# Graph network forward pass with MLPs over 6250 nodes and 206250 edges

A Trainium2 kernel in raw Bass, and a series of changes to it. Each change is traced through the code, then its result is given.

The kernel records one instruction list per engine in `Queue` objects; `do` and `dma` return a token of semaphore and count, and `wait` puts a token in front of a later instruction. In the first pass 13 tiles are built: VectorE makes one-hot rows, TensorE multiplies them into `ps` banks 0 to 3, ScalarE copies the edge counts into one of two buffers, and `spill` writes them to `AD`, while `agg1` and the `mlp1` steps work on earlier tiles. The second and third passes reload tiles into four buffers and run `agg2` and `agg3`, whose matmuls are interleaved by `sweep` with the segments of the generators `chain2` and `chain3`. `verdict` reduces the checks to a flag, and a non-zero flag makes every engine run the general path.

## The inputs

The reference program's inputs, by name, type and shape:

~~~text
x: float32 [6250, 64]
src: int32 [206250]
dst: int32 [206250]
L0_gnn_W1: float32 [64, 128]
L0_gnn_b1: float32 [128]
L0_gnn_W2: float32 [128, 128]
L0_gnn_b2: float32 [128]
L0_gnn_W3: float32 [128, 128]
L0_gnn_b3: float32 [128]
L0_gnn_W4: float32 [128, 64]
L0_gnn_b4: float32 [64]
L1_gnn_WM1: float32 [64, 128]
L1_gnn_bM1: float32 [128]
L1_gnn_WM2: float32 [128, 128]
L1_gnn_bM2: float32 [128]
L1_gnn_WM3: float32 [128, 64]
L1_gnn_bM3: float32 [64]
L1_gnn_WU1: float32 [128, 128]
L1_gnn_bU1: float32 [128]
L1_gnn_WU2: float32 [128, 128]
L1_gnn_bU2: float32 [128]
L1_gnn_WU3: float32 [128, 64]
L1_gnn_bU3: float32 [64]
~~~

## The kernel

This version passes the check below. Parts that the changes do not touch are left out, as marked.

~~~python
from contextlib import ExitStack
import numpy as np
import concourse.bass as bass
from concourse import mybir
ACT = mybir.ActivationFunctionType
ALU = mybir.AluOpType
AX = mybir.AxisListType
F32 = mybir.dt.float32
F16 = mybir.dt.float16
BF16 = mybir.dt.bfloat16
FP8 = mybir.dt.float8e4
I32 = mybir.dt.int32
U16 = mybir.dt.uint16
U8 = mybir.dt.uint8
N = 6250
E = 206250
NB = 49
TAIL = N - 128 * 48
EP, EC = 125, 1650
RUN = 110
NPV = EC // RUN
NG = 25
SLOT = 64
NT = 13
TILE_BYTES = NB * 512
EPS = 1e-5
HIGH_NIBBLES = -0x0F0F0F10
# ... lines 28 to 30 left out
def tile_groups(t):
    return [24] if t == 12 else [2 * t, 2 * t + 1]
def tile_windows(t):
    return 53 if t == 12 else 256
def tile_blocks(t):
    return [(48, 0, TAIL)] if t == 12 else [(4 * t + j, 128 * j, 128) for j in range(4)]
def group_pairs(g):
    return 53 if g == 24 else 128
# ... lines 39 to 52 left out
class Queue:
    def __init__(self, sem):
        self.sem = sem
        self.n = 0
        self.items = []
        self.seen = {}
    def wait(self, *tokens):
        for tok in tokens:
            if tok is None or tok[1] == 0:
                continue
            sem, v = tok
            if self.seen.get(id(sem), 0) < v:
                self.seen[id(sem)] = v
                self.items.append((None, sem, v))
    def do(self, f, *tokens, inc=True):
        self.wait(*tokens)
        if inc:
            self.n += 1
        self.items.append((f, self.sem if inc else None, 1))
        return (self.sem, self.n)
    def dma(self, f, line, *tokens):
        self.wait(*tokens)
        line.n += 16
        self.items.append((f, line.sem, 16))
        return (line.sem, line.n)
# ... lines 78 to 86 left out
    def __init__(self, sem):
        self.sem = sem
        self.n = 0
def general_path(nc, sem, at, d, ps, ID):
    NBLK, ROWS = NB * 128, NB * 128 + 128
    internal = lambda name, f, rows=NBLK: nc.dram_tensor(name, (rows, f), F32, kind="Internal").ap()
# ... lines 93 to 96 left out
    def new(name, shape, dt=F32):
        o = cur[0]
        cur[0] += (int(np.prod(shape[1:])) * mybir.dt.size(dt) + 31) // 32 * 32
        return at("g_" + name, o, shape, dt)
    SI = new("src", [EP, EC], I32)
    DI = new("dst", [EP, EC], I32)
    DF = new("dstf", [EP, EC])
    ZERO = new("zero", [128, 50 * 128])
    W = {}
# ... lines 106 to 108 left out
    ROW = {n: new("r" + n, [128, f]) for n, f in (("b2", 128), ("b4", 64), ("bM3", 64), ("bU3", 64))}
    COL = {n: new("c" + n, [128, 1]) for n in ("b1", "b3", "bM1", "bM2", "bU1", "bU2")}
    LT = new("lower", [128, 128])
    DUMP = new("dump", [128, 1])
    IT = new("it", [128, 129], I32)
    SC = new("sc", [128, 1], I32)
    DC = new("dc", [128, 1])
    DB = new("db", [128, 128])
    EQ = new("eq", [128, 128])
    EL = new("el", [128, 128])
    ND = new("nd", [128, 4])
    TI = new("ti", [128, 1], I32)
    GV = new("gv", [128, 128])
    CV = new("cv", [128, 128])
# ... lines 123 to 127 left out
    SM = new("sm", [128, 16])
# ... lines 129 to 152 left out
    def play(name, e):
        for count, mine, lines, sems, total, start in programs[name]:
# ... lines 155 to 160 left out
            def body(i):
                for k in mine:
                    eng, f, inc, key, _ = lines[k]
                    if k > 0:
                        pk, done = lines[k - 1][3], lines[k - 1][4]
                        e.wait_ge(sems[pk], i * total[pk] + (done + first[pk]))
                        if eng == "gpsimd" and inc == 16:
                            e.sem_inc(aside)
                    elif count > 1:
                        e.wait_ge(sems[lk], i * total[lk] + 1)
                    f(e, i).then_inc(sems[key], inc)
            if count == 1:
                body(0)
# ... lines 174 to 221 left out
    def layer(o, w, v, b, f=128):
        return [te(lambda e, i: e.matmul(ps[0:128, 0, 0:128], w, v, start=True, stop=True)),
                ac(lambda e, i: e.activation(o, ps[0:128, 0, 0:128], ACT.Relu, bias=b))]
    def last_layer(o, w, v, row, f):
        return [te(lambda e, i: e.matmul(ps[:, 1, 0:f], v, w, start=True, stop=True)),
                ve(lambda e, i: e.tensor_tensor(o, ps[:, 1, 0:f], row, op=ALU.add))]
    def turn(o, v, f):
        return [te(lambda e, i: e.matmul(ps[0:f, 2, 0:128], v, ID[:, :], start=True, stop=True)),
                ac(lambda e, i: e.activation(o, ps[0:f, 2, 0:128], ACT.Copy))]
# ... lines 231 to 285 left out
def build_gnn(nc, x, src, dst, W1, b1, W2, b2, W3, b3, W4, b4,
              WM1, bM1, WM2, bM2, WM3, bM3, WU1, bU1, WU2, bU2, WU3, bU3, out, dbg=None):
    ctx = ExitStack()
    sem = lambda name: ctx.enter_context(nc.semaphore(name))
    bc = lambda ap, shape: ap.to_broadcast(shape)
    top = [16512]
    def region(nbytes):
        at = top[0]
        top[0] += (nbytes + 31) // 32 * 32
        assert top[0] <= 229344, top[0]
        return at
    def at(name, offset, shape, dt):
        return nc.alloc_sbuf_tensor_at(name, shape, dt, offset=offset)
    def new(name, shape, dt):
        size = int(np.prod(shape[1:])) * mybir.dt.size(dt)
        return at(name, region(size), shape, dt)
    def area(start, size):
        cur = [start]
        def take(name, shape, dt):
            o = cur[0]
            cur[0] += (int(np.prod(shape[1:])) * mybir.dt.size(dt) + 31) // 32 * 32
            assert cur[0] <= start + size, (name, cur[0] - start, size)
            return at(name, o, shape, dt)
# ... lines 309 to 315 left out
    OHB = [at(f"ohb{i}", rOH + i * 46080, [128, 256, 32], I32) for i in range(2)]
    OHA = [at(f"oha{i}", rOH + i * 46080 + 32768, [128, 256, 13], I32) for i in range(2)]
# ... lines 318 to 320 left out
    XR = later("xr", [128, NB, 64], F32)
    def halved(name, offset, n):
        return (at(name, offset, [128, n], F32), at(name + "h", offset, [128, n], F16),
                at(name + "l", offset + 2 * n, [128, n], F16))
# ... lines 325 to 327 left out
    RHL, QHL = (later(n, [128, 2, 512], F16) for n in ("rhl", "qhl"))
    COL2 = later("cols2", [128, 52], F32)
    VT2 = later("vt2", [128, 49], F32)
    HH = later("hh", [128, 4, 128], F16)
    SC3 = {n: later(f"{n}3", [128, 128], F32) for n in ("wa", "wb", "wc", "sr", "sv")}
    SC3.update({n: later(f"{n}3", [128, 128], I32) for n in ("se", "si")})
    AV = {}
# ... lines 335 to 339 left out
    def counts(i, t):
        return AV[i, t == 12]
    def a8(i, t):
        return counts(i, t)[:].rearrange("p a w -> p (a w)").bitcast(FP8).rearrange("p (a n) -> p a n", a=NB)
    def own(i, t):
        if t == 12:
            return counts(i, t)[0:TAIL, 48, :], ID8[0:TAIL, 0:TAIL].bitcast(U16)
        flat = counts(i, t)[:].rearrange("p a w -> p (a w)")[:, 1024 * t:1024 * t + 1280]
        return (flat.rearrange("p (j x) -> p j x", x=320)[:, :, 0:64],
                bc(ID8[:, :].bitcast(U16).unsqueeze(1), [128, 4, 64]))
    def flat_tile(i, t):
        return counts(i, t)[:].rearrange("p a w -> p (a w)").bitcast(U8)
    early = area(rOH + 46080, 46080)
    DSTS = early("dsts", [EP, EC], I32)
    SRCS = early("srcs", [EP, EC], I32)
    TAB = early("tab", [EP, EC], I32)
    early = area(rA[0], TILE_BYTES)
    LOW = early("low", [EP, NPV, 256], BF16)
    GCUM = early("gcum", [EP, NPV, NG], BF16)
    GONE = early("gone", [EP, NPV, NG], BF16)
    IOT = early("iot", [128, 256], BF16)
    GIO = early("gio", [128, NG], F32)
    GII = early("gii", [128, NG], I32)
    PU = early("pu", [EP, NPV], I32)
    PG = early("pg", [EP, NPV], I32)
    PUF = early("puf", [EP, NPV], F32)
    PGF = early("pgf", [EP, NPV], F32)
    early = area(rA[1], TILE_BYTES)
    X0 = early("x0", [128, NB, 64], F32)
    HF = early("hf", [128, NB, 64], F32)
    ID = new("ident", [128, 128], F32)
    IDB = new("identb", [128, 128], BF16)
    IDH = new("identh", [128, 128], F16)
# ... lines 373 to 380 left out
    WUT, WUH, WUL = halved("wut", region(512), 128)
    WUZ, WZH, WZL = halved("wuz", region(512), 128)
# ... lines 383 to 385 left out
    COLS = new("cols", [128, 16], F32)
    DF = new("df", [128, NG, 2], F32)
    D16 = new("d16", [128, NG, 2], I32)
    IDX = new("idx", [128, NG, 2], I32)
    BASE = new("base", [128, NG, 2], F32)
    PTR = new("ptr", [128, NG, 2], I32)
    PTF = new("ptf", [128, 4], F32)
    CNT = new("cnt", [128, 4], F32)
    VAL = new("val", [128, NT], F32)
    BIA = new("bia", [128, 512], BF16)
    ONB = new("onb", [128, 128], BF16)
    ST = new("st", [128, NB, 6], F32)
    LN = new("ln", [128, 6, NB], F32)
    FLG = new("flg", [128, 8], F32)
    FLI = new("fli", [1, 1], I32)
    ONE = new("one", [128, 1], F32)
    rZ = region(3 * 2048)
    ZT, RT, VT = (at(n, rZ + 2048 * i, [128, 512], F32) for i, n in enumerate(("zt", "rt", "vt")))
    early = area(rZ, 3 * 2048)
    SC = {n: early(f"{n}1", [128, 128], F32) for n in ("wa", "wb", "wc")}
    SC.update({n: early(f"{n}1", [128, 128], I32) for n in ("se", "si")})
    SC["sr"] = early("sr1", [128, 128], F32)
    BP = [early(f"bp{i}", [128, 128], BF16) for i in range(3)]
    ZHL = at("zhl", rZ, [128, 2, 512], F16)
    UCA = new("uca", [128, 8], F32)
    early = area(rZ + 2 * 2048, 2048)
    SV = SC["sv"] = early("sv", [128, 128], F32)
# ... lines 413 to 415 left out
    RB = [gat(f"rb{i}", [128, 4, RUN], I32) for i in range(2)]
    REC = [gat(f"rec{i}", [128, 4, SLOT], I32) for i in range(2)]
    FL = gat("fl", [128, 256], I32)
    FP = gat("fp", [128, 256], I32)
    FX = gat("fx", [128, 256], I32)
    FB = gat("fb", [128, 256], I32)
    FK = gat("fk", [128, 256], BF16)
    TF = [gat(f"tf{i}", [128, 4, 256], BF16) for i in range(2)]
    RM = gat("rm", [128, 4, RUN], BF16)
    gat = area(rG, gsize)
    ACC = gat("acc", [128, 1568], I32)
    rQ1 = rG + 6272
    Q1 = gat("q1", [128, 512], F32)
    OT = [gat(f"ot{i}", [128, 4, 64], F32) for i in range(2)]
    HN = gat("hn", [128, 4, 64], F32)
    ZC = gat("zc", [128, 512], F32)
    ONES = gat("ones", [128, 128], F32)
# ... lines 433 to 435 left out
    ps = ctx.enter_context(nc.psum_tensor("ps", [128, 8, 512], F32))
    psb = lambda: ps[:, 6, :].bitcast(BF16).rearrange("p (k w) -> p k w", k=4)
    tabD = nc.dram_tensor("tabD", (E, 1), I32, kind="Internal").ap()
    AD = nc.dram_tensor("AD", (NT, 128, TILE_BYTES), U8, kind="Internal").ap()
    S = Queue(sem("sp"))
    P = Queue(sem("pool"))
    V = Queue(sem("dve"))
    A = Queue(sem("act"))
    T = Queue(sem("pe"))
    line = lambda name: Line(sem("d_" + name))
    def pool(f, *tokens):
        return P.do(f, (P.sem, P.n), *tokens)
    ld = {}
    def load(q, name, dst_ap, src_ap, *tok):
        ld[name] = q.dma(lambda e: e.dma_start(dst_ap, src_ap), line(name), *tok)
# ... lines 451 to 453 left out
    def load_x(k):
        a = slice(12 * k, 12 * k + 12)
        load(S, f"x{k}", X0[:, a, :], x[128 * a.start:128 * a.stop, :].rearrange("(a p) f -> p a f", p=128))
        if k == 3:
            load(S, "x4", X0[0:TAIL, 48, :], x[6144:N, :], t_x0z)
    load_x(0)
    load_x(1)
    CI = {n: i for i, n in enumerate(["b1", "b3", "bM1", "bM2", "bU1", "bU2"])}
    col = lambda n: COLS[:, CI[n]:CI[n] + 1]
    PHALF = COLS[:, 6:7]
    S3C = COLS[:, 7:8]
    S2C = COLS[:, 8:9]
    UC = COLS[:, 9:10]
    C520 = COLS[0:64, 10:11]
    SIXTEEN = COLS[:, 12:13]
    EXPECT = COLS[:, 13:14]
    IOTI = RT[:, 0:256].bitcast(I32)
# ... lines 471 to 475 left out
    IDI = VT[:, 0:128].bitcast(I32)
# ... lines 477 to 481 left out
    DFI = VT[:, 128:178].bitcast(I32)
# ... lines 483 to 503 left out
    V.do(lambda e: e.tensor_tensor(GONE[:, :, :], bc(GIO[0:EP, :].unsqueeze(1), [EP, NPV, NG]),
                                   bc(PGF[:, :].unsqueeze(2), [EP, NPV, NG]), op=ALU.is_equal))
    V.wait(t_iot)
    C = ps[:, 7, 0:50].rearrange("p (r g) -> p r g", r=2)
    for j in range(NPV):
# ... lines 509 to 541 left out
    def refine(s):
# ... lines 543 to 545 left out
        flat = lambda b: b[:].rearrange("p g r -> p (g r)")[0:n, 2 * g0:2 * g0 + m]
        V.wait(*t_r[s], t_df)
        for c in range(m):
            a = t_rm[s] = V.do(lambda e, c=c: e.tensor_scalar(RM[0:n, c, :], RB[s % 2][0:n, c, :], flat(DF)[:, c:c + 1], None,
# ... lines 550 to 579 left out
    def high_digit(s):
        t = ORDER1[s]
        n, m = group_pairs(tile_groups(t)[0]), 2 * len(tile_groups(t))
        t_fld[s] = A.do(lambda e: e.activation(FK[0:n, 0:64 * m], FX[0:n, 0:64 * m], ACT.Relu, bias=SIXTEEN[0:n, :],
                                               scale=-1.0, accum_out=VAL[0:n, t:t + 1]), t_fx[s], t_tr.get(s - 1), t_cst)
    def transposes(s):
        t = ORDER1[s]
        last = None
        T.wait(t_fld[s], t_fb[s], t_tf.get(s - 1), t_idb, t_mlp_v.get("bank6"))
        fb = FB[:, :].bitcast(BF16).rearrange("p (c two) -> p c two", two=2)
        fp = FP[:, :].bitcast(BF16).rearrange("p (c two) -> p c two", two=2)
# ... lines 591 to 598 left out
    def take_fields(s):
        w = tile_windows(ORDER1[s])
        A.do(lambda e: e.activation(TF[s % 2][:, 0:2, 0:w], psb()[:, 0:2, 0:w], ACT.Copy), t_tr[s], t_oh.get(s - 2))
        yield
        t_tf[s] = t_tf["bank6"] = A.do(lambda e: e.activation(TF[s % 2][:, 2:4, 0:w], psb()[:, 2:4, 0:w], ACT.Copy,
                                                              scale=PHALF), t_cst)
    def onehots(s):
        w = tile_windows(ORDER1[s])
        tf = TF[s % 2]
        V.wait(t_tf[s], t_bld.get(s - 2), *t_tabD)
        for k in range(32):
            V.do(lambda e, k=k: e.scalar_tensor_tensor(OHB[s % 2][:, 0:w, k], tf[:, 0, 0:w], 2.0 + k / 16.0,
# ... lines 611 to 628 left out
    def build_unit(s, u):
        t = ORDER1[s]
        a, ns = units(t)[u]
        pair = unit_no[0] % 2
        unit_no[0] += 1
        T.wait(t_oh[s], t_bk.get(pair))
        w = a
        for h, n in enumerate(ns):
            for c in range(n):
                last = (h == len(ns) - 1 or ns[1] == 0) and c == n - 1
                tok = T.do(lambda e, w=w, h=h, c=c: e.matmul(
                    ps[:, 2 * pair + h, 49 * c:49 * c + 49], OHB[s % 2][:, w, :].bitcast(FP8),
                    OHA[s % 2][:, w, :].bitcast(FP8)[:, 0:NB], start=True, stop=True), inc=last)
                w += 1
        t_bld[s] = tok
        buf = counts(s % 2, t)
        A.wait(tok, t_c, tk.get("h1") if s else None)
        if ns[0] == ns[1]:
            n = ns[0]
            t_bk[pair] = A.do(lambda e: e.activation(
                buf[:, :, a:a + 2 * n].rearrange("p a (h w) -> p h w a", h=2),
                ps[:, 2 * pair:2 * pair + 2, 0:49 * n].rearrange("p h (w a) -> p h w a", a=NB), ACT.Copy))
        else:
            o = a
            for h, n in enumerate(ns):
                if n:
                    t_bk[pair] = A.do(lambda e, o=o, h=h, n=n: e.activation(
                        buf[:, :, o:o + n].rearrange("p a w -> p w a"),
                        ps[:, 2 * pair + h, 0:49 * n].rearrange("p (w a) -> p w a", a=NB), ACT.Copy))
                o += n
        t_ev[s] = t_bk[pair]
    t_own = {}
    def add_own(s):
        v, one = own(s % 2, ORDER1[s])
        t_own[s] = V.do(lambda e: e.tensor_tensor(v, v, one, op=ALU.add), t_ev[s], t_id8)
# ... lines 664 to 673 left out
    def norm_stats(blocks):
        for a in blocks:
            tk["st"] = V.do(lambda e, a=a: e.bn_stats(ST[:, a, :], X0[:, a, :]), ld[f"x{a // 12}"])
# ... lines 677 to 703 left out
    def norm_low(a, b):
        tk["h1"] = pool(lambda e: e.tensor_tensor(H1[:, a:b, 64:128], HF[:, a:b, :], H1[:, a:b, 0:64],
                                                  op=ALU.subtract), norm_apply.high)
    def absolute(dst_ap, src_ap, *tok):
        return V.do(lambda e: e.tensor_scalar(dst_ap.bitcast(I32), src_ap.bitcast(I32), 0x7FFFFFFF, None,
                                              op0=ALU.bitwise_and), *tok)
# ... lines 710 to 723 left out
    def weight_steps():
        WA, WB, WC, SR = (SC[n] for n in ("wa", "wb", "wc", "sr"))
# ... lines 726 to 802 left out
    def weight_steps3():
        yield from halves("wu1", WUT, WUH, WUL, None, None, 64, 8.0, 2.0 ** -12, ld["wuh"], ld["wuhb"], ld["bU1"])
        yield from halves("wuz", WUZ, WZH, WZL, None, S3C, 64, 4160.0, 1.0, tk["s3c"], ld["wuz"], ld["wuzb"])
        yield from results("wu1", col("bU1"), "wu1", "wuz")
        yield from halves("wu2", WU2T, WU2H, WU2L, WU2X, lay["wu1"]["back"], 128, 32768.0, 1.0, ld["wu2"], ld["bU2"])
        yield from results("wu2", col("bU2"), "wu2")
        yield from halves("wu3", WU3T, WU3H, WU3L, WU3X, lay["wu2"]["back"], 128, None, 1.0, ld["wu3"])
# ... lines 810 to 813 left out
    bounds = {v: c2() for v in (4160.0, 8.0, 32768.0)}
    def halves(name, w, high, low, extra, row, rows, bound, unit, *tokens):
        n = w.shape[1]
        o = lay[name] = {k: c2() for k in (("unit", "bound") if bound is not None else ("unit",))}
        pw, pb = ps[:, 3, 0:n], ps[:, 3, 256:257]
        x, y = SC3["wa"][:, 0:n], SC3["wb"][:, 0:n]
        V.wait((V.sem, V.n), *tokens)
        if row is None:
            a = absolute(y, w[:, :])
# ... lines 823 to 848 left out
    def results(name, bias, *layers):
# ... lines 850 to 865 left out
        tk[name] = V.do(lambda e: e.scalar_tensor_tensor(o["bias"], bias, 2048.0, cs["sr"], op0=ALU.mult, op1=ALU.mult))
        V.wait(tk[name])
        yield
    t_mlp_v = {}
    t_agg, t_zt = {}, {}
    t_h2 = {}
    def agg1(s):
# ... lines 873 to 878 left out
        order = [blk for blk in range(NB) if blk not in mine] + mine
        def one(k, i):
            tok = T.do(lambda e: e.matmul(z, H1[:, i, :], v[:, i, :], start=(k == 0), stop=(k == NB - 1)),
                       t_ev[s], t_zt.get(s - 2), tk["w2s"] if s else None, tk["h1"], t_own[s] if i in mine else None,
                       inc=(k == NB - 1))
            if k == NB - 1:
                t_agg[s] = tok
        for k, i in enumerate(order):
            steps.append(lambda k=k, i=i: one(k, i))
        return steps
    def mlp1_take(s):
        n = 2 * tile_windows(ORDER1[s])
        t_zt[s] = A.do(lambda e: e.activation(ZT[:, 0:n], ps[:, 4 + s % 2, 0:n], ACT.Copy), t_agg[s], t_mlp_v.get(("w1", s - 1)),
                        tk["w2s"])
    def mlp1_a(s):
        n = 2 * tile_windows(ORDER1[s])
        t_mlp_v["w1", s] = T.do(lambda e: e.matmul(ps[:, 6, 0:n], W1S[:, :], ZT[:, 0:n], start=True, stop=True),
                                t_zt[s], tk["w1s"], t_tf.get("bank6"), tk["w2s"])
        t_mlp_v["bank6"] = t_mlp_v["r", s] = A.do(lambda e: e.activation(RT[:, 0:n], ps[:, 6, 0:n], ACT.Relu, bias=col("b1")),
                               t_mlp_v["w1", s], t_mlp_v.get(("w2", s - 1)), ld["b1"])
    def mlp1_b(s):
        t = ORDER1[s]
        bl = tile_blocks(t)
        m, w = bl[0][2], 128 * len(bl)
        T.do(lambda e: e.matmul(ps[0:m, 7, 0:w], ONB[:, 0:m], BIA[:, 0:w], start=True, stop=False),
             t_mlp_v.get(("lo", s - 1)), tk["w2s"], t_onb, t_idx, inc=False)
        for k, (blk, c0, _) in enumerate(bl):
            tok = T.do(lambda e, c0=c0, last=(k == len(bl) - 1): e.matmul(
                ps[0:m, 7, c0:c0 + 128], RT[:, c0:c0 + m], W2S[:, :], start=False, stop=last), t_mlp_v["r", s])
        t_mlp_v["w2", s] = tok
        b0, nb = bl[0][0], len(bl)
        v3 = ps[0:m, 7, 0:w].rearrange("p (b f) -> p b f", f=128)
        t_mlp_v["hi", s] = A.do(lambda e: e.activation(H2[0:m, b0:b0 + nb, 0:128], v3, ACT.Relu), t_mlp_v["w2", s])
    def mlp1_lo(s):
        t = ORDER1[s]
        bl = tile_blocks(t)
        m, nb, b0 = bl[0][2], len(bl), bl[0][0]
        v3 = ps[0:m, 7, 0:128 * nb].rearrange("p (b f) -> p b f", f=128)
        t_h2[t] = t_mlp_v["lo", s] = V.do(lambda e: e.scalar_tensor_tensor(
            H2[0:m, b0:b0 + nb, 128:256], v3, 0.0, H2[0:m, b0:b0 + nb, 0:128],
            op0=ALU.max, op1=ALU.subtract), t_mlp_v["hi", s])
# ... lines 920 to 922 left out
    spans = lambda t: (tile_blocks(t)[0][0], len(tile_blocks(t)), tile_blocks(t)[0][2])
    def reload(order, i, key, *tokens):
        t = order[i]
        nb = NB * 2 * tile_windows(t)
        b = buf2(i) if key == 2 else buf3(i)
        t_ld[key, i] = S.dma(lambda e: e.dma_start(flat_tile(b, t), AD[t, :, 0:nb]), l_a[b], t_spill[t], *tokens)
    def buf2(i):
        return (i + 1) % 4
    def buf3(i):
        return buf2(12 - i % 4)
    def agg2(i):
        t = ORDER2[i]
        n = 2 * tile_windows(t)
        v = a8(buf2(i), t)
        z = ps[:, i % 2, 0:n]
        steps = []
        def one(blk, half, first, last):
            tok = T.do(lambda e: e.matmul(z, H2[:, blk, 128 * half:128 * half + 128], v[:, blk, :], start=first, stop=last),
                       t_ld.get((2, i)), m2.get(("zt", i - 2)), t_h2[12 if blk == 48 else blk // 4], t_own[L], inc=last)
            if last:
                t_z2[i] = tok
        for blk in range(NB):
            for half in range(2):
                steps.append(lambda blk=blk, half=half: one(blk, half, blk + half == 0, blk + half == NB))
        return steps
    def check_tile(i):
        t = ORDER2[i]
        flat = counts(buf2(i), t)[:].rearrange("p a w -> p (a w)")
        if t == 12:
            parts = [(ACC[:, :].bitcast(U16)[:, 0:NB * 53], flat)]
        else:
            parts = [(ACC[:, :], flat.bitcast(I32)[:, 1568 * k:1568 * k + 1568]) for k in range(4)]
        for acc, part in parts:
            yield
            t_or[i] = t_or["last"] = V.do(lambda e, acc=acc, part=part: e.tensor_tensor(acc, acc, part, op=ALU.bitwise_or),
                                          t_or["last"], t_ld.get((2, i)), t_own[L])
    def parts_of(f, high, low, *tokens):
        h = A.do(lambda e: e.activation(high, f, ACT.Copy, scale=2.0 ** -11), *tokens)
        return h, V.do(lambda e: e.scalar_tensor_tensor(low, high, -2048.0, f, op0=ALU.mult, op1=ALU.add), h)
    def relu_parts(m_, key, i, F, HL, bank, n, name, tok, *free):
        o = lay[name]
        r = A.do(lambda e: e.activation(F[:, 0:n], ps[:, bank, 0:n], ACT.Relu, bias=o["bias"], scale=o["scale"]),
                 tok, tk[name], *free)
        m_[key, i] = r
        return parts_of(F[:, 0:n], HL[:, 0, 0:n], HL[:, 1, 0:n], r)
    def products(bank, n, high, low, extra, HL, name, t_high, t_low, *tokens):
        T.wait(t_high, *tokens, tk[name])
        T.do(lambda e: e.matmul(ps[:, bank, 0:n], high[:, :], HL[:, 0, 0:n], start=True, stop=False), inc=False)
        T.do(lambda e: e.matmul(ps[:, bank, 0:n], low[:, :], HL[:, 0, 0:n], start=False, stop=False), inc=False)
        return T.do(lambda e: e.matmul(ps[:, bank, 0:n], extra[:, :], HL[:, 1, 0:n], start=False, stop=True), t_low)
    def node_products(bank, bl, high, low, extra, HL, name, t_high, t_low, *tokens):
        T.wait(t_high, *tokens, tk[name])
        m = bl[0][2]
        for k, (_, c0, _) in enumerate(bl):
            for j, (part, w) in enumerate(((0, high), (0, low), (1, extra))):
                last = k == len(bl) - 1 and j == 2
                tok = T.do(lambda e, k=k, c0=c0, j=j, part=part, w=w: e.matmul(
                    ps[0:m, bank, 64 * k:64 * k + 64], HL[:, part, c0:c0 + m], w[:, :], start=(j == 0), stop=(j == 2)), t_low if j == 2 else None, inc=last)
        return tok
    def chain2(i):
        t = ORDER2[i]
        n = 2 * tile_windows(t)
        b0, nb, m = spans(t)
        bl = tile_blocks(t)
        cols = slice(128 * b0, 128 * b0 + n)
        b64 = lambda bank: ps[0:m, bank, 0:64 * nb].rearrange("p (b f) -> p b f", f=64)
        z = ps[:, i % 2, 0:n]
        m2["zt", i] = A.do(lambda e: e.activation(ZC[:, 0:n], z, ACT.Copy, scale=2048.0), t_z2[i], m2.get(("zl", i - 1)),
                           t_tr[NT - 1])
        zh, zl = m2["zh", i], m2["zl", i] = parts_of(ZC[:, 0:n], ZHL[:, 0, 0:n], ZHL[:, 1, 0:n], m2["zt", i], m2.get(("a", i - 1)), t_mlp_v["w1", NT - 1])
        yield
        m2["a", i] = products(6, n, W3H, W3L, W3X, ZHL, "w3", zh, zl, m2.get(("v3", i - 1)), t_mlp_v["r", NT - 1])
        rh, rl = relu_parts(m2, "r", i, RT, RHL, 6, n, "w3", m2["a", i], m2.get(("e", i - 1)), t_mlp_v["w2", NT - 1])
        yield
        b = node_products(7, bl, W4H, W4L, W4X, RHL, "w4", rh, rl, m2.get(("q2", i - 1)), t_mlp_v["lo", NT - 1])
        x2 = V.do(lambda e: e.scalar_tensor_tensor(XR[0:m, b0:b0 + nb, :], b64(7), lay["w4"]["unit"][0:m, :],
                                                   XR[0:m, b0:b0 + nb, :], op0=ALU.mult, op1=ALU.add), b, tk["xr"])
        for k in range(nb):
            st = V.do(lambda e, k=k: e.bn_stats(ST[0:m, b0 + k, :], XR[0:m, b0 + k, :]), x2)
        sl = slice(b0, b0 + nb)
        L = lambda j: LN[0:m, j, sl]
        V.do(lambda e: e.tensor_tensor(L(0), ST[0:m, sl, 1], ST[0:m, sl, 4], op=ALU.add), st)
        d = V.do(lambda e: e.tensor_tensor(L(1), ST[0:m, sl, 1], ST[0:m, sl, 4], op=ALU.subtract))
        q = V.do(lambda e: e.tensor_tensor(L(2), ST[0:m, sl, 2], ST[0:m, sl, 5], op=ALU.add))
        d = V.do(lambda e: e.scalar_tensor_tensor(L(1), L(1), 0.25, L(1), op0=ALU.mult, op1=ALU.mult), d)
        q = V.do(lambda e: e.scalar_tensor_tensor(L(2), L(2), 1.0 / 64, L(1), op0=ALU.mult, op1=ALU.add), d, q)
        q = V.do(lambda e: e.tensor_scalar(L(2), L(2), EPS, None, op0=ALU.add), q)
        box = [q]
        for _ in rsqrt_steps(V, L(3), L(2), L(1), box):
            pass
        q = box[0]
        yield
# ... lines 1015 to 1020 left out
        hi = A.do(lambda e: e.activation(HH[0:m, 0:nb, 0:64], HN[0:m, 0:nb, :], ACT.Copy), h)
        lo = V.do(lambda e: e.tensor_tensor(HH[0:m, 0:nb, 64:128], HN[0:m, 0:nb, :], HH[0:m, 0:nb, 0:64],
                                            op=ALU.subtract), hi)
        yield
        for k, (blk, c0, mm) in enumerate(bl):
            m2["tr", i] = T.do(lambda e, k=k, c0=c0: e.matmul(ps[:, 5, c0:c0 + m], HH[0:m, k, :], IDH[0:m, 0:m],
                                                              start=True, stop=True), lo, m2.get(("h2t", i - 1)))
        t_h2t[t] = m2["h2t", i] = A.do(lambda e: e.activation(H2T[:, cols], ps[:, 5, 0:n], ACT.Copy, scale=512.0), m2["tr", i])
        t_xb[t] = pool(lambda e: e.tensor_tensor(XR[0:m, b0:b0 + nb, :], XR[0:m, b0:b0 + nb, :],
                                                 bc(BU3R[0:m, :].unsqueeze(1), [m, nb, 64]), op=ALU.add), h, ld["bu3"])
        yield
        T.do(lambda e: e.matmul(ps[:, 6, 0:n], WM1H[:, :], H2T[:, cols], start=True, stop=False),
             m2["h2t", i], tk["wm1"], m2["r", i], inc=False)
        c = T.do(lambda e: e.matmul(ps[:, 6, 0:n], WM1L[:, :], H2T[:, cols], start=False, stop=True))
        q1h, m2["q1lo", i] = relu_parts(m2, "q1", i, Q1, QHL, 6, n, "wm1", c, m2.get(("d", i - 1)))
        yield
        d = m2["d", i] = products(7, n, WM2H, WM2L, WM2X, QHL, "wm2", q1h, m2["q1lo", i], x2)
        q2h, m2["q2lo", i] = relu_parts(m2, "q2", i, RT, RHL, 7, n, "wm2", d, b)
        yield
        m2["e", i] = node_products(6, bl, WM3H, WM3L, WM3X, RHL, "wm3", q2h, m2["q2lo", i], m2["q1", i])
        v3 = VT[0:m, 0:64 * nb].rearrange("p (b f) -> p b f", f=64)
        m2["v3", i] = V.do(lambda e: e.scalar_tensor_tensor(v3, b64(6), 2.0 ** -3, bc(BM3R[0:m, :].unsqueeze(1), [m, nb, 64]),
                                                            op0=ALU.mult, op1=ALU.add), m2["e", i], m2.get(("lo", i - 1)))
        _, m2["lo", i] = parts_of(v3, H3[0:m, sl, 0:64], H3[0:m, sl, 64:128], m2["v3", i], t_h3z)
        t_h3[t] = m2["lo", i]
    m3, t_z3, t_out = {}, {}, {}
    t_apart = {}
    def take_own(i):
        t = ORDER3[i]
        v, one = own(buf3(i), t)
        t_apart[i] = V.do(lambda e: e.tensor_tensor(v, v, one, op=ALU.subtract), t_ld.get((3, i)),
                          t_z2[12 - i] if i < 4 else None, t_id8)
    def agg3(i):
        t = ORDER3[i]
        n = 2 * tile_windows(t)
        v = a8(buf3(i), t)
        z = ps[:, (i + 1) % 4, 0:n]
        steps = []
        order = [blk for tt in ORDER2 for blk, _, _ in tile_blocks(tt)]
        def one(k, blk):
            tok = T.do(lambda e: e.matmul(z, H3[:, blk, :], v[:, blk, :], start=(k == 0), stop=(k == NB - 1)),
                       t_ld.get((3, i)), m3.get(("zt", i - 4)), t_h3[12 if blk == 48 else blk // 4],
                       m2["zt", NT - 1 if i >= 3 else NT - 2], t_apart[i], inc=(k == NB - 1))
            if k == NB - 1:
                t_z3[i] = tok
        for k, blk in enumerate(order):
            steps.append(lambda k=k, blk=blk: one(k, blk))
        return steps
    def chain3(i):
        t = ORDER3[i]
        n = 2 * tile_windows(t)
        b0, nb, m = spans(t)
        bl = tile_blocks(t)
        cols = slice(128 * b0, 128 * b0 + n)
        T.do(lambda e: e.matmul(ps[:, 5, 0:n], WUH[:, :], H2T[:, cols], start=True, stop=False),
             t_h2t[t], tk["wu1"], m3.get(("h", i - 1)), m2["h2t", NT - 1], inc=False)
        q = T.do(lambda e: e.matmul(ps[:, 5, 0:n], WUL[:, :], H2T[:, cols], start=False, stop=True))
        m3["h", i] = A.do(lambda e: e.activation(Q1[:, 0:n], ps[:, 5, 0:n], ACT.Identity, bias=lay["wu1"]["bias"],
                                                 scale=lay["wu1"]["scale"]), q, m3.get(("qlo", i - 1)), m2["q1lo", NT - 1])
        z = ps[:, (i + 1) % 4, 0:n]
        z2 = ZHL[:].rearrange("p h n -> p (h n)")
        q = A.do(lambda e: e.activation(ZC[0:64, 0:n], z[64:128, :], ACT.Copy), t_z3[i],
                 m3.get(("zt", i - 1)), m2["zl", NT - 1])
        m3["zt", i] = V.do(lambda e: e.scalar_tensor_tensor(VT[0:64, 0:n], z[0:64, :], 2048.0, ZC[0:64, 0:n], op0=ALU.mult,
                                                            op1=ALU.add), q,
                           m3.get(("zl", i - 1)), m2["lo", NT - 1])
        _, m3["zl", i] = parts_of(VT[0:64, 0:n], z2[0:64, 0:n], z2[64:128, 0:n], m3["zt", i], m3.get(("a", i - 1)),
                               m2["a", NT - 1])
        yield
        T.do(lambda e: e.matmul(ps[:, 6, 0:n], WZH[:, :], z2[:, 0:n], start=True, stop=False),
             m3["zl", i], tk["wu1"], m3.get(("o", i - 1)), m2["v3", NT - 1], inc=False)
        m3["a", i] = T.do(lambda e: e.matmul(ps[:, 6, 0:n], WZL[:, :], z2[:, 0:n], start=False, stop=True))
        f = RT[:, 0:n]
        m3["r", i] = V.do(lambda e: e.scalar_tensor_tensor(f, ps[:, 6, 0:n], lay["wuz"]["scale"], Q1[:, 0:n], op0=ALU.mult,
                                                           op1=ALU.add), m3["a", i], m3["h", i], m2["q2lo", NT - 1])
        r = A.do(lambda e: e.activation(f, f, ACT.Relu), m3["r", i])
        rh, rl = parts_of(f, RHL[:, 0, 0:n], RHL[:, 1, 0:n], r, m3.get(("b", i - 1)), m2["e", NT - 1])
        yield
        m3["b", i] = products(7, n, WU2H, WU2L, WU2X, RHL, "wu2", rh, rl, m3.get(("q", i - 1)), m2["q2", NT - 1])
        qh, m3["qlo", i] = relu_parts(m3, "q", i, Q1, QHL, 7, n, "wu2", m3["b", i], m3.get(("c", i - 1)), m2["d", NT - 1])
        yield
        m3["c", i] = node_products(6, bl, WU3H, WU3L, WU3X, QHL, "wu3", qh, m3["qlo", i], m3["r", i])
        m3["o", i] = V.do(lambda e: e.scalar_tensor_tensor(
            OT[i % 2][0:m, 0:nb, :], ps[0:m, 6, 0:64 * nb].rearrange("p (b f) -> p b f", f=64), lay["wu3"]["unit"][0:m, :],
            XR[0:m, b0:b0 + nb, :], op0=ALU.mult, op1=ALU.add), m3["c", i], t_xb[t], t_out.get(i - 2))
        rows = out[128 * b0:128 * b0 + n, :]
        t_out[i] = S.dma(lambda e: e.dma_start(rows.rearrange("(b p) f -> p b f", p=m), OT[i % 2][0:m, 0:nb, :]),
                         l_ot[i % 2], m3["o", i])
    t_xb = {}
    def take(gen, n):
        for _ in range(n):
            next(gen, None)
    gather_runs(0)
    S.wait(*t_r[0])
    load_x(2)
    load_x(3)
# ... lines 1117 to 1176 left out
    for _ in take_fields(1):
        pass
    take(oh, 3)
    take(weights, 1)
# ... lines 1181 to 1184 left out
    take(apply, 4)
    norm_low(24, NB)
    take(weights, 1)
    take(oh, 26)
    L = NT - 1
    w2 = iter(())
    AT_U = {0: (7, 2, 3, 5), 1: (4, 6, 7, 9)}
    for s in range(NT):
        if s >= 1:
            add_own(s - 1)
            spill(s - 1)
        agg = agg1(s - 1) if s >= 1 else []
        nu = len(units(ORDER1[s]))
        oh = onehots(s + 1) if s + 1 < NT else iter(())
        tfs = iter(())
        done = 0
        at_u = AT_U.get(s, (2, 6, 7, 9))
        for u in range(13):
            if u < nu:
                build_unit(s, u)
            if u == 0 and s >= 2:
                mlp1_take(s - 2)
            while done < len(agg) * (u + 1) // 13:
                agg[done]()
                done += 1
            if s >= 2:
                if u == 2:
                    mlp1_a(s - 2)
                if u == 5:
                    mlp1_b(s - 2)
                if u == 8:
                    mlp1_lo(s - 2)
            if s + 2 < NT:
                if u == at_u[0] and s + 3 < NT:
# ... lines 1219 to 1247 left out
        if 1 <= s < L:
            A.wait(t_agg[s - 1], t_spill[ORDER1[s - 1]])
    add_own(L)
    spill(L)
# ... lines 1252 to 1258 left out
    t_h3z = pool(lambda e: e.memset(H3[96:128, 48, :], 0.0), t_agg[L])
    def expectation():
        a = V.do(lambda e: e.tensor_scalar(SRC2[:, :], SRC2[:, :], 9, None, op0=ALU.logical_shift_right), ld["src2"])
        yield
        tk["exp"] = A.do(lambda e: e.activation(SRC2[:, :], SRC2[:, :], ACT.Copy, accum_out=EXPECT[0:EP, :]), a, t_cst)
    def sweep(nsteps, agg, parts):
        for p in range(nsteps):
            for f in parts.get(p, ()):
                f()
            agg[p]()
    def put(frac, f):
        parts.setdefault(min(n - 1, int(frac * n)), []).append(f)
    def spread(gen, *fracs):
        for fr in fracs:
            put(fr, lambda: next(gen, None))
        return gen
    for i in range(NT):
        agg = agg2(i)
        n = len(agg)
        parts = {}
        if i == 0:
            spread(w2, *(k / n for k in range(n)))
            for j, at_n in ((L - 1, 0.02), (L, 0.2)):
                if j == L:
                    put(at_n - 0.03, lambda: mlp1_take(L))
                put(at_n, lambda j=j: mlp1_a(j))
                put(at_n + 0.08, lambda j=j: mlp1_b(j))
                put(at_n + 0.12, lambda j=j: mlp1_lo(j))
        elif ORDER2[i] == 12:
            ch = spread(chain2(i - 1), 0.0, 0.5)
        elif ORDER2[i - 1] == 12:
            spread(ch, 0.0, 0.24, 0.34, 0.39, 0.49, 0.60)
            spread(chain2(i - 1), 0.40, 0.66, 0.71, 0.86, 0.90, 0.92, 0.95, 0.99)
        else:
            spread(chain2(i - 1), 0.0, 0.11, 0.23, 0.42, 0.52, 0.57, 0.68, 0.80)
        if i == 1:
            spread(expectation(), 0.48, 0.92)
        if i == 5:
            w3 = weight_steps3()
        if i >= 5:
            spread(w3, *(0.83 + 0.01 * k for k in range(12)))
        orc = check_tile(i)
        spread(orc, *((0.0, 0.25, 0.40, 0.61, 0.73) if ORDER2[i - 1] == 12 else (0.0, 0.005, 0.43, 0.575, 0.81)))
        sweep(n, agg, parts)
        for _ in orc:
            pass
        for _ in w2:
            pass
        if i + 4 < NT:
            reload(ORDER2, i + 4, 2, t_z2[i], t_or[i])
    def verdict():
        w = 1568
        a = t_or["last"]
        while w > 49:
            w //= 2
            a = V.do(lambda e, w=w: e.tensor_tensor(ACC[:, 0:w], ACC[:, 0:w], ACC[:, w:2 * w], op=ALU.bitwise_or), a)
        yield
        a = V.do(lambda e: e.tensor_scalar(ACC[:, 0:49], ACC[:, 0:49], HIGH_NIBBLES, None, op0=ALU.bitwise_and), a)
        b = V.do(lambda e: e.tensor_reduce(FLG[:, 0:1], VAL[:, :], axis=AX.X, op=ALU.add))
        V.do(lambda e: e.tensor_tensor(FLG[:, 0:1], FLG[:, 0:1], EXPECT, op=ALU.add), b, tk["exp"])
        yield
        a = V.do(lambda e: e.tensor_scalar(VT2[:, :], ACC[:, 0:49], 0.0, None, op0=ALU.not_equal), a)
        yield
        a = V.do(lambda e: e.tensor_reduce(FLG[:, 1:2], VT2[:, :], axis=AX.X, op=ALU.add), a)
        a = T.do(lambda e: e.matmul(ps[0:1, 4, 0:2], ONE[:, :], FLG[:, 0:2], start=True, stop=True), a, t_cst)
        yield
        a = V.do(lambda e: e.tensor_scalar(FLG[0:1, 2:3], ps[0:1, 4, 0:1], 16.0 * E, None, op0=ALU.not_equal), a)
        verdict.tok = V.do(lambda e: e.tensor_tensor(FLI[0:1, 0:1], ps[0:1, 4, 1:2], FLG[0:1, 2:3], op=ALU.add), a)
    for _ in w3:
        pass
    judge = verdict()
    for i in range(NT):
        agg = agg3(i)
        parts = {}
        if i == 0:
            first = agg
            continue
        if i == 1:
            for k in range(3):
                take_own(k)
            agg = first[:-4] + agg[:-4] + first[-4:] + agg[-4:]
        n = len(agg)
        if 1 < i < NT - 1:
            put(0.9, lambda i=i: take_own(i + 1))
        if i == 1:
            spread(chain2(NT - 1), 0.0, 0.10, 0.22, 0.40, 0.50, 0.55, 0.66, 0.77)
        elif i == 2:
            spread(chain3(0), 0.0, 0.22, 0.45, 0.68)
            ch = spread(chain3(1), 0.6, 0.85)
        elif i == 3:
            spread(ch, 0.0, 0.22)
            spread(chain3(2), 0.2, 0.4, 0.62, 0.85)
        else:
            spread(chain3(i - 1), 0.0, 0.24, 0.5, 0.76)
        if i > 2:
            spread(judge, 0.8)
        sweep(n, agg, parts)
        for k in (0, 1) if i == 1 else (i,):
            if k + 4 < NT:
                reload(ORDER3, k + 4, 3, t_z3[k], t_or["last"])
    for _ in chain3(NT - 1):
        pass
    for i in range(NT - 2, NT):
        S.wait(t_out[i])
    t_flag = verdict.tok
    S.wait(t_flag)
    if dbg is not None:
        for name, ap_fn, toks in (("H2", lambda: H2[:].rearrange("p a f -> p (a f)"), []),
                                  ("VAL", lambda: VAL[:, :], [t_fld[L]]),
                                  ("ACC", lambda: ACC[:, :], [t_or["last"]])):
            if name in dbg:
                S.wait(S.dma(lambda e, name=name, ap_fn=ap_fn: e.dma_start(dbg[name], ap_fn()), line("dbg" + name), *toks))
    for t, tok in t_spill.items():
        S.wait(tok)
    for q in (P, V, A, T):
        q.wait(t_flag)
    G = general_path(nc, sem, at, dict(
        x=x, src=src, dst=dst, W1=W1, b1=b1, W2=W2, b2=b2, W3=W3, b3=b3, W4=W4, b4=b4, WM1=WM1, bM1=bM1, WM2=WM2,
        bM2=bM2, WM3=WM3, bM3=bM3, WU1=WU1, bU1=bU1, WU2=WU2, bU2=bU2, WU3=WU3, bU3=bU3, out=out),
        ps, ID)
    def run(name, q, e):
        q.play(e)
        bad = e.alloc_register(f"bad_{name}")
        e.reg_load(bad, FLI[0:1, 0:1])
        with e.If_ne(bad, 0):
            G(name, e)
    with nc.Block() as block:
        @block.sync
        def _(e):
            run("sync", S, e)
        @block.gpsimd
        def _(e):
            run("gpsimd", P, e)
        @block.vector
        def _(e):
            run("vector", V, e)
        @block.scalar
        def _(e):
            run("scalar", A, e)
        @block.tensor
        def _(e):
            run("tensor", T, e)
    ctx.close()
_INS = ['x', 'src', 'dst',
# ... lines 1403 to 1405 left out
_OUTS = [((6250, 64), 'float32')]
def kernel(**inputs):
# ... lines 1408 to 1413 left out
    for name in _INS:
        a = _np.ascontiguousarray(inputs[name])
        arrays[f"in_{name}_dram"] = a
        args.append(nc.dram_tensor(f"in_{name}_dram", a.shape, _mybir.dt.from_np(a.dtype), kind="ExternalInput").ap())
    for i, (shape, dtype) in enumerate(_OUTS):
        dt = _mybir.dt.from_np(_np.dtype(dtype))
        args.append(nc.dram_tensor(f"out_{i}_dram", shape, dt, kind="ExternalOutput").ap())
# ... lines 1421 to 1425 left out
~~~

## The check

Each version is built for the chip and then run in the instruction-level simulator with its race detector on. The run must end, and the outputs must be finite and agree with the reference within bounds. A version can fail by a data race (a PSUM bank conflict among them), a semaphore race, a deadlock, NaN or inf, wrong values, a read of memory that it has not written, or a refusal by the build. The simulator fills memory that was never written with NaN and refuses most reads of bytes that still belong to an earlier tile.

## Change 1, to the kernel above

~~~diff
--- before.py
+++ after.py
@@ -958,7 +958,7 @@
                                           t_or["last"], t_ld.get((2, i)), t_own[L])
     def parts_of(f, high, low, *tokens):
         h = A.do(lambda e: e.activation(high, f, ACT.Copy, scale=2.0 ** -11), *tokens)
-        return h, V.do(lambda e: e.scalar_tensor_tensor(low, high, -2048.0, f, op0=ALU.mult, op1=ALU.add), h)
+        return V.do(lambda e: e.scalar_tensor_tensor(low, high, -2048.0, f, op0=ALU.mult, op1=ALU.add), h)
     def relu_parts(m_, key, i, F, HL, bank, n, name, tok, *free):
         o = lay[name]
         r = A.do(lambda e: e.activation(F[:, 0:n], ps[:, bank, 0:n], ACT.Relu, bias=o["bias"], scale=o["scale"]),
@@ -989,12 +989,12 @@
         z = ps[:, i % 2, 0:n]
         m2["zt", i] = A.do(lambda e: e.activation(ZC[:, 0:n], z, ACT.Copy, scale=2048.0), t_z2[i], m2.get(("zl", i - 1)),
                            t_tr[NT - 1])
-        zh, zl = m2["zh", i], m2["zl", i] = parts_of(ZC[:, 0:n], ZHL[:, 0, 0:n], ZHL[:, 1, 0:n], m2["zt", i], m2.get(("a", i - 1)), t_mlp_v["w1", NT - 1])
-        yield
-        m2["a", i] = products(6, n, W3H, W3L, W3X, ZHL, "w3", zh, zl, m2.get(("v3", i - 1)), t_mlp_v["r", NT - 1])
-        rh, rl = relu_parts(m2, "r", i, RT, RHL, 6, n, "w3", m2["a", i], m2.get(("e", i - 1)), t_mlp_v["w2", NT - 1])
-        yield
-        b = node_products(7, bl, W4H, W4L, W4X, RHL, "w4", rh, rl, m2.get(("q2", i - 1)), t_mlp_v["lo", NT - 1])
+        m2["zl", i] = zl = parts_of(ZC[:, 0:n], ZHL[:, 0, 0:n], ZHL[:, 1, 0:n], m2["zt", i], m2.get(("a", i - 1)), t_mlp_v["w1", NT - 1])
+        yield
+        m2["a", i] = products(6, n, W3H, W3L, W3X, ZHL, "w3", zl, m2.get(("v3", i - 1)), t_mlp_v["r", NT - 1])
+        lo = relu_parts(m2, "r", i, RT, RHL, 6, n, "w3", m2["a", i], m2.get(("e", i - 1)), t_mlp_v["w2", NT - 1])
+        yield
+        b = node_products(7, bl, W4H, W4L, W4X, RHL, "w4", lo, m2.get(("q2", i - 1)), t_mlp_v["lo", NT - 1])
         x2 = V.do(lambda e: e.scalar_tensor_tensor(XR[0:m, b0:b0 + nb, :], b64(7), lay["w4"]["unit"][0:m, :],
                                                    XR[0:m, b0:b0 + nb, :], op0=ALU.mult, op1=ALU.add), b, tk["xr"])
         for k in range(nb):
@@ -1032,16 +1032,16 @@
         T.do(lambda e: e.matmul(ps[:, 6, 0:n], WM1H[:, :], H2T[:, cols], start=True, stop=False),
              m2["h2t", i], tk["wm1"], m2["r", i], inc=False)
         c = T.do(lambda e: e.matmul(ps[:, 6, 0:n], WM1L[:, :], H2T[:, cols], start=False, stop=True))
-        q1h, m2["q1lo", i] = relu_parts(m2, "q1", i, Q1, QHL, 6, n, "wm1", c, m2.get(("d", i - 1)))
-        yield
-        d = m2["d", i] = products(7, n, WM2H, WM2L, WM2X, QHL, "wm2", q1h, m2["q1lo", i], x2)
-        q2h, m2["q2lo", i] = relu_parts(m2, "q2", i, RT, RHL, 7, n, "wm2", d, b)
-        yield
-        m2["e", i] = node_products(6, bl, WM3H, WM3L, WM3X, RHL, "wm3", q2h, m2["q2lo", i], m2["q1", i])
+        m2["q1lo", i] = lo = relu_parts(m2, "q1", i, Q1, QHL, 6, n, "wm1", c, m2.get(("d", i - 1)))
+        yield
+        d = m2["d", i] = products(7, n, WM2H, WM2L, WM2X, QHL, "wm2", lo, x2)
+        m2["q2lo", i] = lo = relu_parts(m2, "q2", i, RT, RHL, 7, n, "wm2", d, b)
+        yield
+        m2["e", i] = node_products(6, bl, WM3H, WM3L, WM3X, RHL, "wm3", lo, m2["q1", i])
         v3 = VT[0:m, 0:64 * nb].rearrange("p (b f) -> p b f", f=64)
         m2["v3", i] = V.do(lambda e: e.scalar_tensor_tensor(v3, b64(6), 2.0 ** -3, bc(BM3R[0:m, :].unsqueeze(1), [m, nb, 64]),
                                                             op0=ALU.mult, op1=ALU.add), m2["e", i], m2.get(("lo", i - 1)))
-        _, m2["lo", i] = parts_of(v3, H3[0:m, sl, 0:64], H3[0:m, sl, 64:128], m2["v3", i], t_h3z)
+        m2["lo", i] = parts_of(v3, H3[0:m, sl, 0:64], H3[0:m, sl, 64:128], m2["v3", i], t_h3z)
         t_h3[t] = m2["lo", i]
     m3, t_z3, t_out = {}, {}, {}
     t_apart = {}
@@ -1084,7 +1084,7 @@
         m3["zt", i] = V.do(lambda e: e.scalar_tensor_tensor(VT[0:64, 0:n], z[0:64, :], 2048.0, ZC[0:64, 0:n], op0=ALU.mult,
                                                             op1=ALU.add), q,
                            m3.get(("zl", i - 1)), m2["lo", NT - 1])
-        _, m3["zl", i] = parts_of(VT[0:64, 0:n], z2[0:64, 0:n], z2[64:128, 0:n], m3["zt", i], m3.get(("a", i - 1)),
+        m3["zl", i] = parts_of(VT[0:64, 0:n], z2[0:64, 0:n], z2[64:128, 0:n], m3["zt", i], m3.get(("a", i - 1)),
                                m2["a", NT - 1])
         yield
         T.do(lambda e: e.matmul(ps[:, 6, 0:n], WZH[:, :], z2[:, 0:n], start=True, stop=False),
@@ -1094,12 +1094,12 @@
         m3["r", i] = V.do(lambda e: e.scalar_tensor_tensor(f, ps[:, 6, 0:n], lay["wuz"]["scale"], Q1[:, 0:n], op0=ALU.mult,
                                                            op1=ALU.add), m3["a", i], m3["h", i], m2["q2lo", NT - 1])
         r = A.do(lambda e: e.activation(f, f, ACT.Relu), m3["r", i])
-        rh, rl = parts_of(f, RHL[:, 0, 0:n], RHL[:, 1, 0:n], r, m3.get(("b", i - 1)), m2["e", NT - 1])
-        yield
-        m3["b", i] = products(7, n, WU2H, WU2L, WU2X, RHL, "wu2", rh, rl, m3.get(("q", i - 1)), m2["q2", NT - 1])
-        qh, m3["qlo", i] = relu_parts(m3, "q", i, Q1, QHL, 7, n, "wu2", m3["b", i], m3.get(("c", i - 1)), m2["d", NT - 1])
-        yield
-        m3["c", i] = node_products(6, bl, WU3H, WU3L, WU3X, QHL, "wu3", qh, m3["qlo", i], m3["r", i])
+        lo = parts_of(f, RHL[:, 0, 0:n], RHL[:, 1, 0:n], r, m3.get(("b", i - 1)), m2["e", NT - 1])
+        yield
+        m3["b", i] = products(7, n, WU2H, WU2L, WU2X, RHL, "wu2", lo, m3.get(("q", i - 1)), m2["q2", NT - 1])
+        m3["qlo", i] = lo = relu_parts(m3, "q", i, Q1, QHL, 7, n, "wu2", m3["b", i], m3.get(("c", i - 1)), m2["d", NT - 1])
+        yield
+        m3["c", i] = node_products(6, bl, WU3H, WU3L, WU3X, QHL, "wu3", lo, m3["r", i])
         m3["o", i] = V.do(lambda e: e.scalar_tensor_tensor(
             OT[i % 2][0:m, 0:nb, :], ps[0:m, 6, 0:64 * nb].rearrange("p (b f) -> p b f", f=64), lay["wu3"]["unit"][0:m, :],
             XR[0:m, b0:b0 + nb, :], op0=ALU.mult, op1=ALU.add), m3["c", i], t_xb[t], t_out.get(i - 2))
@@ -1303,7 +1303,7 @@
         for _ in orc:
             pass
         for _ in w2:
-            pass
+            print("w2 left")
         if i + 4 < NT:
             reload(ORDER2, i + 4, 2, t_z2[i], t_or[i])
     def verdict():
@@ -1325,7 +1325,7 @@
         a = V.do(lambda e: e.tensor_scalar(FLG[0:1, 2:3], ps[0:1, 4, 0:1], 16.0 * E, None, op0=ALU.not_equal), a)
         verdict.tok = V.do(lambda e: e.tensor_tensor(FLI[0:1, 0:1], ps[0:1, 4, 1:2], FLG[0:1, 2:3], op=ALU.add), a)
     for _ in w3:
-        pass
+        print("w3 left")
     judge = verdict()
     for i in range(NT):
         agg = agg3(i)
~~~

`parts_of` and `relu_parts` now return only the vector token, which callers pass to `products` and `node_products` in place of two, and the `w2` and `w3` drain loops print. Two things are to be checked: whether the first `products` matmul into `ps` bank 6 follows the previous tile's `"v3"` read, also where two `chain2` generators overlap, and whether `node_products` writes bank 7 only after `"q2"` of the previous tile.

`products` still declares `t_high, t_low, *tokens`. The `"w3"` call passes `zl, m2.get(("v3", i - 1)), t_mlp_v["r", NT - 1]`, so the `"v3"` token lands in `t_low`, which only the third matmul waits for. The `W3H` and `W3L` matmuls into bank 6 have `zl`. When one `chain2` ends before the next starts, `zl` is a later VectorE count than the previous `"v3"` and covers it.

When `ORDER2[i - 1] == 12` two generators overlap, with 98 steps in the sweep. `chain2(i - 1)` issues `zl` at 0.40, step 39; `ch` issues `"v3"` at 0.60, step 58; the `"w3"` products follow at 0.66, step 64. There `zl` precedes `"v3"` on VectorE, so its count says nothing about that read. After six aggregation matmuls TensorE may write bank 6, with `start=True`, before or while VectorE reads it.

In `node_products` for `"w4"`, `"q2"` also lands in `t_low`. But `lo` waits for a ScalarE copy queued behind `"q2"`, and that queue is strict FIFO, so bank 7 is ordered. Bank 6 is not.

Verdict: it fails with a data race.

Result: the version failed with a data race.

~~~text
PsumBankConflict: PSUM bank conflict (core 0): DVE READ(ps) and the earlier PE WRITE(ps) both use PSUM bank 6, partitions 0-31, and nothing orders them: the earlier instruction is PE instruction #4558 and engine DVE is only synchronized with PE instructions through #4550. Two engines may not access one 2048-byte PSUM bank within the same 32-partition quadrant at the same time, reads included and whether or not their bytes overlap (here partitions 0-127 on PE and 0-127 on DVE): the bank is one single-ported RAM per partition and the hardware does not arbitrate. On trn2 the NEFF runs to completion and NRT reports TRAINIUM_NC_ERROR_TYPE_PSUM_COLLISION (NRT_EXEC_COMPLETED_WITH_ERR, code 1004), a colliding read can return corrupted data and a colliding Activation or DVE write is mostly dropped; measured for every pairing of a PE write, an Activation read or write and a DVE read or write in one block, clean across quadrants and across banks. Order the two with a semaphore wait, or put them on different banks. (neuron-cc's scheduler fences such pairs, in a pass concourse does not run; Tile serializes the accesses to each PSUM bank.)
[cut]
~~~

## Change 2, to the kernel above

~~~diff
--- before.py
+++ after.py
@@ -1188,6 +1188,7 @@
     take(oh, 26)
     L = NT - 1
     w2 = iter(())
+    LEAD = {1: 20}
     AT_U = {0: (7, 2, 3, 5), 1: (4, 6, 7, 9)}
     for s in range(NT):
         if s >= 1:
@@ -1200,6 +1201,10 @@
         done = 0
         at_u = AT_U.get(s, (2, 6, 7, 9))
         for u in range(13):
+            if u == 0:
+                while done < LEAD.get(s, 0):
+                    agg[done]()
+                    done += 1
             if u < nu:
                 build_unit(s, u)
             if u == 0 and s >= 2:
@@ -1272,33 +1277,53 @@
         for fr in fracs:
             put(fr, lambda: next(gen, None))
         return gen
+    AT = {
+        "mlp1": (0.0, 0.02, 0.10, 0.14, 0.17, 0.2, 0.28, 0.32),
+        "one": (0.0, 0.11, 0.23, 0.42, 0.52, 0.57, 0.68, 0.80),
+        "expect": (0.48, 0.92),
+        "usual": (0.0, 0.11, 0.23, 0.42, 0.52, 0.57, 0.68, 0.80),
+        "short": (0.0, 0.5),
+        "late": (0.0, 0.24, 0.34, 0.39, 0.49, 0.60),
+        "after": (0.40, 0.66, 0.71, 0.86, 0.90, 0.92, 0.95, 0.99),
+        "check": (0.0, 0.005, 0.43, 0.575, 0.81),
+        "check after": (0.0, 0.25, 0.40, 0.61, 0.73),
+        "w3": (0.83, 0.84, 0.85, 0.86, 0.87, 0.88, 0.89, 0.90, 0.91, 0.92, 0.93, 0.94),
+        "last": (0.0, 0.10, 0.22, 0.40, 0.50, 0.55, 0.66, 0.77),
+        "third 0": (0.0, 0.22, 0.45, 0.68),
+        "third 1": (0.5, 0.8),
+        "third 1b": (0.0, 0.22),
+        "third 2": (0.58, 0.7, 0.85, 0.98),
+        "third": (0.0, 0.24, 0.5, 0.76),
+        "own": (0.9,),
+        "judge": (0.8,),
+    }
     for i in range(NT):
         agg = agg2(i)
         n = len(agg)
         parts = {}
         if i == 0:
             spread(w2, *(k / n for k in range(n)))
-            for j, at_n in ((L - 1, 0.02), (L, 0.2)):
-                if j == L:
-                    put(at_n - 0.03, lambda: mlp1_take(L))
-                put(at_n, lambda j=j: mlp1_a(j))
-                put(at_n + 0.08, lambda j=j: mlp1_b(j))
-                put(at_n + 0.12, lambda j=j: mlp1_lo(j))
+            where = iter(AT["mlp1"])
+            for j in (L - 1, L):
+                for f in (mlp1_take, mlp1_a, mlp1_b, mlp1_lo):
+                    a = next(where)
+                    if f is not mlp1_take or j == L:
+                        put(a, lambda f=f, j=j: f(j))
         elif ORDER2[i] == 12:
-            ch = spread(chain2(i - 1), 0.0, 0.5)
+            ch = spread(chain2(i - 1), *AT["short"])
         elif ORDER2[i - 1] == 12:
-            spread(ch, 0.0, 0.24, 0.34, 0.39, 0.49, 0.60)
-            spread(chain2(i - 1), 0.40, 0.66, 0.71, 0.86, 0.90, 0.92, 0.95, 0.99)
+            spread(ch, *AT["late"])
+            spread(chain2(i - 1), *AT["after"])
         else:
-            spread(chain2(i - 1), 0.0, 0.11, 0.23, 0.42, 0.52, 0.57, 0.68, 0.80)
+            spread(chain2(i - 1), *AT["one" if i == 1 else "usual"])
         if i == 1:
-            spread(expectation(), 0.48, 0.92)
+            spread(expectation(), *AT["expect"])
         if i == 5:
             w3 = weight_steps3()
         if i >= 5:
-            spread(w3, *(0.83 + 0.01 * k for k in range(12)))
+            spread(w3, *AT["w3"])
         orc = check_tile(i)
-        spread(orc, *((0.0, 0.25, 0.40, 0.61, 0.73) if ORDER2[i - 1] == 12 else (0.0, 0.005, 0.43, 0.575, 0.81)))
+        spread(orc, *AT["check after" if ORDER2[i - 1] == 12 else "check"])
         sweep(n, agg, parts)
         for _ in orc:
             pass
@@ -1325,7 +1350,7 @@
         a = V.do(lambda e: e.tensor_scalar(FLG[0:1, 2:3], ps[0:1, 4, 0:1], 16.0 * E, None, op0=ALU.not_equal), a)
         verdict.tok = V.do(lambda e: e.tensor_tensor(FLI[0:1, 0:1], ps[0:1, 4, 1:2], FLG[0:1, 2:3], op=ALU.add), a)
     for _ in w3:
-        pass
+        print("w3 left")
     judge = verdict()
     for i in range(NT):
         agg = agg3(i)
~~~

The first 20 `agg1(0)` steps move ahead of `build_unit(1, 0)`, the second pass takes its positions from a table `AT`, and the `w3` drain loop prints. Two things are to be checked: whether those 20 matmuls wait for `t_ev[0]` and `tk["h1"]` without a wait cycle against the later builds, and whether `AT["mlp1"]` gives each `mlp1` step its former position and order.

At `s = 1`, `add_own(0)` has set `t_own[0]`, the last `build_unit(0, u)` has set `t_ev[0]`, and `norm_low(24, NB)` set `tk["h1"]` before the loop. Each early step names `t_ev[0]` and `tk["h1"]`; a step names `t_own[0]` only for a block in `mine`, and `order` puts those blocks last. The evictions behind `t_ev[0]` wait for builds of `s = 0`, which stand ahead of the 20 matmuls in TensorE's list. Every wait therefore points to something issued earlier, and no circle can close. The steps read buffer 0, while `build_unit(1, u)` fills buffer 1 through banks 0 to 3; `mlp1_take(0)` takes the sum from bank 4. The unit loop resumes at `u = 5`, where `49 * 6 // 13` is 22, and reaches 49 at `u = 12`.

`AT["mlp1"]` has eight entries for two tiles of four functions. The entry 0.0 is consumed for `mlp1_take` of `L - 1` and skipped. The others give 0.02, 0.10, 0.14 for `L - 1` and 0.17, 0.2, 0.28, 0.32 for `L`. With `n = 98` these are steps 1, 9, 13, 16, 19, 27 and 31, exactly those of the old sums, and no two coincide.

Verdict: it passes the check.

Result: the version passed the check.

## Change 3, on top of change 2

~~~diff
--- before.py
+++ after.py
@@ -1321,14 +1321,14 @@
         if i == 5:
             w3 = weight_steps3()
         if i >= 5:
-            spread(w3, *AT["w3"])
+            spread(w3, *(0.83 + 0.01 * k for k in range(12)))
         orc = check_tile(i)
-        spread(orc, *AT["check after" if ORDER2[i - 1] == 12 else "check"])
+        spread(orc, *((0.0, 0.25, 0.40, 0.61, 0.73) if ORDER2[i - 1] == 12 else (0.0, 0.005, 0.43, 0.575, 0.81)))
         sweep(n, agg, parts)
         for _ in orc:
             pass
         for _ in w2:
-            pass
+            print("w2 left")
         if i + 4 < NT:
             reload(ORDER2, i + 4, 2, t_z2[i], t_or[i])
     def verdict():
@@ -1350,7 +1350,7 @@
         a = V.do(lambda e: e.tensor_scalar(FLG[0:1, 2:3], ps[0:1, 4, 0:1], 16.0 * E, None, op0=ALU.not_equal), a)
         verdict.tok = V.do(lambda e: e.tensor_tensor(FLI[0:1, 0:1], ps[0:1, 4, 1:2], FLG[0:1, 2:3], op=ALU.add), a)
     for _ in w3:
-        print("w3 left")
+        pass
     judge = verdict()
     for i in range(NT):
         agg = agg3(i)
@@ -1364,19 +1364,19 @@
             agg = first[:-4] + agg[:-4] + first[-4:] + agg[-4:]
         n = len(agg)
         if 1 < i < NT - 1:
-            put(0.9, lambda i=i: take_own(i + 1))
+            put(AT["own"][0], lambda i=i: take_own(i + 1))
         if i == 1:
-            spread(chain2(NT - 1), 0.0, 0.10, 0.22, 0.40, 0.50, 0.55, 0.66, 0.77)
+            spread(chain2(NT - 1), *AT["last"])
         elif i == 2:
-            spread(chain3(0), 0.0, 0.22, 0.45, 0.68)
-            ch = spread(chain3(1), 0.6, 0.85)
+            spread(chain3(0), *AT["third 0"])
+            ch = spread(chain3(1), *AT["third 1"])
         elif i == 3:
-            spread(ch, 0.0, 0.22)
-            spread(chain3(2), 0.2, 0.4, 0.62, 0.85)
+            spread(ch, *AT["third 1b"])
+            spread(chain3(2), *AT["third 2"])
         else:
-            spread(chain3(i - 1), 0.0, 0.24, 0.5, 0.76)
+            spread(chain3(i - 1), *AT["third"])
         if i > 2:
-            spread(judge, 0.8)
+            spread(judge, *AT["judge"])
         sweep(n, agg, parts)
         for k in (0, 1) if i == 1 else (i,):
             if k + 4 < NT:
~~~

The third pass now takes its positions from `AT`, which moves `chain3(1)` and `chain3(2)`, while `w3` and `check_tile` return to literal positions and the print moves to the `w2` loop. Two things are to be checked: whether `chain3(1)` starts after `chain3(0)` has recorded the `"qlo"` token guarding `Q1`, and whether all of `chain3(2)` is issued after `chain3(1)` ends and before `chain3(3)` begins.

`chain3` has three yields, so four segments, and `agg3` gives 49 steps in the sweep at `i == 2`. `chain3(0)` runs at 0.0, 0.22, 0.45 and 0.68, which are steps 0, 10, 22 and 33. Its third segment, at step 22, records `m3["qlo", 0]`. `chain3(1)` now starts at 0.5, step 24, so `m3.get(("qlo", i - 1))` in front of the write to `Q1` returns a real token. The other lookups of that segment, `"h"`, `"zt"`, `"zl"` and `"a"` of tile 0, date from steps 0 and 10. Its second segment, at 0.8, is step 39, after step 33 recorded `"o"`, which guards bank 6.

In the sweep at `i == 3`, `ch` finishes `chain3(1)` at steps 0 and 10. `chain3(2)` runs at 0.58, 0.7, 0.85 and 0.98, which are steps 28, 34, 41 and 48, the last still inside the sweep. `chain3(3)` begins at step 0 of the sweep at `i == 4`. Every `i - 1` lookup of both tiles therefore finds its token, and no wait is dropped.

Verdict: it passes the check.

Result: the version passed the check.
